# A change to a kernel

A Trainium2 kernel in raw Bass. Each change is traced through the code before it is run; then its result is given, and at the end why.

## The inputs

The reference program's inputs, by name, type and shape:

~~~text
x: float32 [8, 128, 128]
ctx_1024: float32 [8, 128, 128]
L0_attn_c_attn_w: float32 [384, 128]
L0_attn_c_attn_b: float32 [384]
L0_attn_q2l_w: float32 [32, 8]
L0_attn_q2l_b: float32 [32]
L0_attn_kv2l_w: float32 [32, 8]
L0_attn_kv2l_b: float32 [32]
L0_attn_l2o_w: float32 [8, 32]
L0_attn_l2o_b: float32 [8]
L0_attn_wqk_w: float32 [32, 32]
L0_attn_wqk_b: float32 [32]
L0_attn_cproj_w: float32 [128, 128]
L0_attn_cproj_b: float32 [128]
L0_xattn_wq_w: float32 [128, 128]
L0_xattn_wq_b: float32 [128]
L0_xattn_wk_w: float32 [128, 128]
L0_xattn_wk_b: float32 [128]
L0_xattn_wv_w: float32 [128, 128]
L0_xattn_wv_b: float32 [128]
L0_xattn_wo_w: float32 [128, 128]
L0_xattn_wo_b: float32 [128]
L0_ffn_Win: float32 [128, 64]
L0_ffn_bin_: float32 [64]
L0_ffn_W1: float32 [64, 16]
L0_ffn_b1: float32 [64, 16]
L0_ffn_W2: float32 [64, 16]
L0_ffn_b2: float32 [64]
L0_ffn_Wout: float32 [64, 128]
L0_ffn_bout: float32 [128]
L1_attn_pos_phases: float32 [2048, 128]
L1_attn_Wpv: float32 [128, 128]
L1_attn_bpv: float32 [128]
L1_attn_Wk: float32 [128, 128]
L1_attn_bk: float32 [128]
L1_attn_Wkv: float32 [128, 128]
L1_attn_bkv: float32 [128]
L1_attn_Wg1: float32 [256, 128]
L1_attn_bg1: float32 [128]
L1_attn_Wg2: float32 [128, 1]
L1_attn_bg2: float32 [1]
L1_attn_Wb1: float32 [128, 64]
L1_attn_bb1: float32 [64]
L1_attn_Wb2: float32 [64, 2]
L1_attn_bb2: float32 [2]
L1_attn_ln_g: float32 [128]
L1_attn_ln_b: float32 [128]
L1_attn_Wo: float32 [128, 128]
L1_attn_bo: float32 [128]
L1_xattn_wq: float32 [128, 128]
L1_xattn_bq: float32 [128]
L1_xattn_wk: float32 [128, 128]
L1_xattn_bk: float32 [128]
L1_xattn_wv: float32 [128, 128]
L1_xattn_bv: float32 [128]
L1_xattn_wo: float32 [128, 128]
L1_xattn_bo: float32 [128]
L1_ffn_W1: float32 [512, 128]
L1_ffn_b1: float32 [512]
L1_ffn_W2: float32 [128, 512]
L1_ffn_b2: float32 [128]
L2_attn_Wi: float32 [128, 128]
L2_attn_bi: float32 [128]
L2_attn_Wh: float32 [128, 128]
L2_attn_bh: float32 [128]
L2_xattn_WQ: float32 [128, 128]
L2_xattn_WK: float32 [128, 128]
L2_xattn_WV: float32 [128, 128]
L2_xattn_Wout: float32 [128, 128]
L2_xattn_p_param: float32 [128]
L2_xattn_shift: float32 [128]
L2_ffn_Wg: float32 [8, 128]
L2_ffn_W1: float32 [8, 512, 128]
L2_ffn_b1: float32 [8, 512]
L2_ffn_Wo: float32 [128, 256]
L2_ffn_bo: float32 [128]
L3_attn_Wq: float32 [128, 128]
L3_attn_Wk: float32 [128, 128]
L3_attn_Wv: float32 [128, 128]
L3_attn_Wo: float32 [128, 128]
L3_xattn_Wq: float32 [128, 128]
L3_xattn_bq: float32 [128]
L3_xattn_Wk: float32 [128, 128]
L3_xattn_bk: float32 [128]
L3_xattn_Wv: float32 [128, 128]
L3_xattn_bv: float32 [128]
L3_xattn_Wo: float32 [128, 128]
L3_xattn_bo: float32 [128]
L3_ffn_w_gate: float32 [512, 128]
L3_ffn_w_up: float32 [512, 128]
L3_ffn_w_down: float32 [128, 512]
~~~

## The kernel

This version passes the check below. Parts that the changes do not touch are left out, as marked.

~~~python
from contextlib import ExitStack
import numpy as np
import concourse.bass as bass
from concourse import mybir
ALU = mybir.AluOpType
ACT = mybir.ActivationFunctionType
AXIS_X = mybir.AxisListType.X
F32 = mybir.dt.float32
BF16 = mybir.dt.bfloat16
B, T, D = 8, 128, 128
H, HD = 16, 8
HH = H // 2
# ... lines 13 to 56 left out
    def step(self, name):
        assert self.names[self.n] == name, (self.names[self.n], name)
        self.n += 1
        return 1
    def after(self, name):
        return self.base + self.names.index(name) + 1
def build(nc, packs, x_dram, ctx_dram, out_dram):
    with ExitStack() as ctx:
# ... lines 65 to 106 left out
        mask16 = sb("mask16", [128, T], BF16)
# ... lines 108 to 116 left out
        psum = ctx.enter_context(nc.psum_tensor("psum", [128, 8, 512], F32))
        ident = W("C", "identity")
        pe_done, act_done, vec_done, pool_done = (sem(x) for x in ("pe_done", "act_done", "vec_done", "pool_done"))
        P, A, V, G = Steps(), Steps(), Steps(), Steps()
# ... lines 121 to 147 left out
        def bank(n, width=512, rows=128):
# ... lines 149 to 214 left out
        LN = dict(pe=["xT0", "xT1"], act=["root", "xnT0", "xnT1"], vec=["stats", "aggr", "rstd", "xn0", "xn1"])
        def ln_vector(vec, source, target, again=""):
# ... lines 217 to 248 left out
        def keep_busy(pe, n, count):
            for _ in range(count):
                pe.matmul(by_batch(n), ident16[:], over_batches(ident16[:], HB), start=True, stop=True)
        def ln_tensor(pe, busy=14):
            keep_busy(pe, 1, busy)
# ... lines 254 to 294 left out
        bias16 = flat(contextT[:]).bitcast(BF16)
        peaks, p_inv = small[:, 20], small[:, 21, 0:1]
        p_abs, p_sign, p_used, p_moved = (small[:, 16 + j, 0:1] for j in range(4))
        mean_v, mean_z = S(4), S(5)
        turns, red, absolute = (S(6)[:, j] for j in range(3))
        late_half = flat(S(9)[:, HB:B]).bitcast(BF16)
        normed_halves = normedT_padded[:].rearrange("p b t -> p (b t)")[:, 0:B * T].bitcast(BF16)
        stack_at = lambda j: flat_all(scratch[:, j:j + 4]).bitcast(BF16).rearrange("p (q b t) -> p q b t", q=HH, b=B)
        ahead_copies = [(m, slot) for m in range(PARTS) for slot in KEY_PARTS if KEY_PARTS[slot] == m]
        ahead = {
            "L0": dict(n=0, full=S(8), stack=stack_at(10), table=mean_values, parts=(
                ternary["L3"][:, 0:2].rearrange("p a f -> p (a f)"), ternary["L1"][:].rearrange("p a f -> p (a f)"), late_half)),
            "L1": dict(n=1, full=S(17), stack=stack_at(4), table=values, parts=(
                normed_halves[:, 0:B * T], normed_halves[:, B * T:2 * B * T], flat(S(16)[:, HB:B]).bitcast(BF16))),
            "L2": dict(n=2, full=S(19), stack=stack_at(4), table=mean_values, parts=(
                flat(S(16)).bitcast(BF16)[:, 0:B * T], flat(S(16)).bitcast(BF16)[:, B * T:2 * B * T],
                flat(S(18)[:, 0:HB]).bitcast(BF16))),
            "L3": dict(n=3, full=S(14), stack=stack_at(10), table=mean_values, parts=(
                flat(S(15)).bitcast(BF16)[:, 0:B * T], flat(S(15)).bitcast(BF16)[:, B * T:2 * B * T], late_half)),
        }
        def ahead_count(pack, m):
            return PARTS * ahead[pack]["n"] + m + 1
        def as_rows(part):
            return part.rearrange("p (b t) -> p b t", b=B)
        def high_ahead(engine, pack):
            home = ahead[pack]
            engine.tensor_copy(home["parts"][0], flat(home["full"])).then_inc(parts_ahead, 1)
        def rest_ahead(pool, pack):
            home = ahead[pack]
            pool.wait_ge(parts_ahead, ahead_count(pack, 0))
            pool.tensor_tensor(flat(home["full"]), flat(home["full"]), home["parts"][0], ALU.subtract).then_inc(
                pool_done, G.step("ahead_rest"))
        def low_ahead(pool, pack):
            home = ahead[pack]
            pool.wait_ge(parts_ahead, ahead_count(pack, 1))
            pool.tensor_tensor(home["parts"][2], flat(home["full"]), home["parts"][1], ALU.subtract).then_inc(parts_ahead, 1)
        def values_ahead(pool, pack, wait):
            table, vb = head_values(ahead[pack]["table"]), W(pack, "xv_b").rearrange("p (q t d) -> p q t d", t=2, d=HD)
            pool.wait_ge(act_done, A.after(wait))
            for b in range(B):
                last = pool.tensor_tensor(table[:, b], table[:, b], vb, ALU.add)
            last.then_inc(pool_done, G.step("ahead_values"))
        def constant_rows(queue, stack, constant):
            return queue.dma_start(stack[PEAK_SLOT::SLOTS].rearrange("r q b t -> r (q b t)"),
                                   constant[:].unsqueeze(1).broadcast_to([128, B, T]))
        def ones_ahead(queue, pack):
            constant_rows(queue, ahead[pack]["stack"], minus_ones).then_inc(keys_ahead, 16)
        def stack_ahead(queue, pack, copies):
            for m, slot in copies:
                queue.wait_ge(parts_ahead, ahead_count(pack, m))
                queue.dma_start(ahead[pack]["stack"][slot::SLOTS], as_rows(ahead[pack]["parts"][m])).then_inc(
                    keys_ahead, 16)
        def stacked_attention(pack, q, k, scale, q_b=None, k_b=None, wv=None, vb=None, ob=None, values=values,
                              self_attention=False, mask=None, keep=None, bias=None, prepare=False):
            made = [] if wv is None else ["v0", "v1"]
            source = normedT if self_attention else contextT
            n = stages_so_far["all"]
            done = B * n
            done_biased, done_masked = B * stages_so_far["biased"], B * stages_so_far["masked"]
            stages_so_far["all"] += 1
            stages_so_far["biased"] += bias is not None
            stages_so_far["masked"] += mask is not None
            ctx_all = normed
            early = not self_attention
            key_stack = own_stack if self_attention else ahead[pack]["stack"]
            grouped = mask is None and bias is None
            direct = 2
            def placed(b):
                return 16 * (len(range(direct + (direct + b) % 2, B, 2)) * n + (b - direct) // 2 + 1)
            done_grouped = B * stages_so_far["grouped"]
            done_turned = done - done_grouped
            stages_so_far["grouped"] += grouped
            sums, n_mats = small[:, 0], len(ternary_weights)
            c1, c2 = 6.28125, float(2 * np.pi - 6.28125)
            plan(pe=[*(["wsum", "mean"] if prepare else []), *LN["pe"], "q0", "q1"] if early else
                 [*LN["pe"], "q0", "q1", "k", *made, "ahead_k", "ahead_v0", "ahead_v1"],
                 act=([*LN["act"], "qhigh0",
                      *(["mean", "p_abs", "p_sign", "ln", "exp"] if prepare else [])] if early else
                      [*LN["act"], "qhigh0", "khigh"]),
                 vec=([*LN["vec"], *(["wclip", "wrec", "rows0", "rows1", "rows2", "rows3"] if prepare else []),
# ... lines 375 to 382 stand in the diff
                return act.copy(out, source) if bias is None else act.activation(out, source, ACT.Identity, bias=bias)
            def rest(vec, out, source, bias, high):
                return vec.scalar_tensor_tensor(out=out, in0=source, scalar=0.0 if bias is None else bias, in1=high,
                                                op0=ALU.add, op1=ALU.subtract)
            def sums_bank(b):
                return 6 + b % 2 if grouped else 6
            def peaks_bank(b):
                return 6 + b % 2 if grouped and b != 2 else 7
            def tile_of(stack, t, p, b):
                return stack[TILE * t:TILE * t + TILE, p, b]
            def stack_keys_of(queue, m, h, slots):
                if m == 0:
                    queue.wait_ge(act_done, A.after("khigh"))
                elif m == 1:
                    queue.wait_ge(vec_done, V.after("kmid"))
                else:
                    queue.wait_ge(pool_done, G.after("klow"))
                for slot in slots:
                    if KEY_PARTS[slot] == m:
                        queue.dma_start(key_stack[slot::SLOTS, :, HB * h:HB * h + HB], half(key_parts[:, m], h)).then_inc(
                            keys_stacked_second if h else keys_stacked, 16)
            def stack_queries_of(queue, m, h, slots):
                if m == 0 and h == 0:
                    queue.wait_ge(act_done, A.after("qhigh0"))
                else:
                    queue.wait_ge(vec_done, V.after(f"{('qhigh', 'qmid', 'qlow')[m]}{h}"))
                for slot in slots:
                    if QUERY_PARTS[slot] == m:
                        queue.dma_start(query_stack[slot::SLOTS, :, HB * h:HB * h + HB],
                                        half(query_parts[:, m], h)).then_inc(queries_stacked[h], 16)
            def stack_copies(queue, query_slots, key_slots):
                for h in range(2):
                    for m in range(PARTS):
                        stack_queries_of(queue, m, h, query_slots)
                        if not early:
                            stack_keys_of(queue, m, h, key_slots)
            with nc.Block() as block:
                @block.sync
                def _(sync):
                    sync.wait_ge(vec_done, V.after("aggr"))
                    constant_rows(sync, query_stack, zeros).then_inc(queries_stacked[0], 16)
                    if not early:
                        constant_rows(sync, key_stack, minus_ones).then_inc(keys_stacked, 16)
                    stack_copies(sync, (0, 1, 5, 4), (0, 2, 3))
                    if not early:
                        ones_ahead(sync, "L3")
                    for b in range(direct, B):
                        sync.wait_ge(peaks_copied, done + b + 1)
                        sync.dma_start(query_stack[PEAK_SLOT::SLOTS, :, b], peaksT[:, b % 2]).then_inc(
                            peaks_placed[b % 2], 16)
                        if not early:
                            at = TERMS * (b - direct) // (B - direct)
                            stack_ahead(sync, "L3", ahead_copies[at:TERMS * (b + 1 - direct) // (B - direct)])
                @block.tensor
                def _(pe):
                    def k_product():
                        for h in range(2):
                            last = pe.matmul(bank(4 + h), k, half(source, h), start=True, stop=True)
                        last.then_inc(pe_done, P.step("k"))
                    def v_product():
                        for h in range(len(made)):
                            for i in range(HB):
                                last = pe.matmul(by_batch(2 + h)[:, i], source[:, HB * h + i], wv, start=True, stop=True)
                            last.then_inc(pe_done, P.step(f"v{h}"))
                    def products_ahead():
                        for h in range(2):
                            last = pe.matmul(bank(h), W("L3", "xk"), half(contextT, h), start=True, stop=True)
                        last.then_inc(pe_done, P.step("ahead_k"))
                        for h in range(2):
                            pe.wait_ge(vec_done, V.after(f"v{h}"))
                            for i in range(HB):
                                last = pe.matmul(by_batch(2 + h)[:, i], contextT[:, HB * h + i], W("L3", "xv"), start=True,
                                                 stop=True)
                            last.then_inc(pe_done, P.step(f"ahead_v{h}"))
                    def scores(b, h):
                        if b == 0 and h == 0:
                            if early:
                                pe.wait_ge(keys_ahead, 16 * (TERMS + 1) * (ahead[pack]["n"] + 1))
                            else:
                                pe.wait_ge(keys_stacked, 16 * (TERMS + 1))
                        if b == HB and h == 0 and not early:
                            pe.wait_ge(keys_stacked_second, 16 * TERMS)
                        if b == 0 and h == 0:
                            if not early:
                                pe.wait_ge(vec_done, V.after("ahead_k"))
                            pe.wait_ge(act_done, A.after("xnT1"))
                            if mask is not None:
                                pe.wait_ge(vec_done, V.after("mask16"))
# ... lines 471 to 476 left out
                        elif h == 1 and not early:
                            pe.wait_ge(vec_done, V.after("ahead_v1"))
                        elif h == 1 and output["here"] is not None:
                            pe.wait_ge(vec_done, V.after("added1"))
                        for t in range(2):
                            if mask is not None:
                                pe.matmul(by_batch(2 * h + t), ident16[:], over_batches(mask16[:], HB), start=True, stop=False)
# ... lines 484 to 486 left out
                        alone = mask is None and bias is None
# ... lines 488 to 497 left out
                        if b >= 4:
                            pe.wait_ge(sums_taken if grouped else results_made, done + b - 3)
                        pe.matmul(psum[0:128, peaks_bank(b), 2 * T:3 * T], peak_parts[:], ident16[:], start=True,
                                  stop=True).then_inc(peaks_turned, 1)
                    def turned(b, h):
                        if h == 0 and b < direct:
                            pe.wait_ge(peaks_copied, done + b + 1)
                        elif h == 0:
                            pe.wait_ge(peaks_placed[b % 2], placed(b))
                        if b or h:
                            if bias is None:
                                pe.wait_ge(half_probs, 2 * (done + b) + h)
                            else:
                                pe.wait_ge(turned_biased, 2 * (done_biased + b) + h)
                        else:
                            pe.wait_ge(vec_done, V.after("clear"))
                            if prepare:
                                pe.wait_ge(act_done, A.after("mean"))
                        by_product = mask is not None and h == 1
                        if by_product:
                            for t in range(2):
                                pe.matmul(by_batch(4 + t), mask16[:], over_batches(ident16[:], HB), start=True, stop=False)
                        for i in range(HB):
                            for t in range(2):
                                last = pe.matmul(by_batch(4 + t)[:, i],
                                                 tile_of(key_stack, t, HB * h + i, b),
                                                 tile_of(query_stack, t, HB * h + i, b),
                                                 start=not by_product and (b >= direct or i == 0),
                                                 stop=b >= direct and (not by_product or i == HB - 1))
                        if b < direct:
                            for i in range(HB):
                                for t in range(2):
                                    tile, pair = slice(TILE * t, TILE * t + PARTS * HH), HB * h + i
                                    last = pe.matmul(by_batch(4 + t)[:, i],
                                                     peak_rows[tile, pair:pair + 1].broadcast_to([PARTS * HH, T]),
                                                     peaksT[tile, b % 2], start=False, stop=i == HB - 1)
                        last.then_inc(turned_made, 1)
                    def weigh(b, h):
                        if h == 0 and grouped:
                            if b >= 2:
                                pe.wait_ge(sums_taken, done + b - 1)
                            pe.wait_ge(peaks_copied, done + min(b + 3 if b else 2, B))
                        elif h == 0 and b:
                            pe.wait_ge(sums_taken, done + b)
                        if mask is None or h == 1:
                            pe.wait_ge(half_probs, 2 * (done + b) + h + 1)
                        else:
                            pe.wait_ge(first_half_kept, done_masked + b + 1)
                        for t in range(2):
                            for i in range(HB):
                                last = pe.matmul(psum[LAT * i:LAT * i + 2 * (HD + 1), sums_bank(b), h * T:(h + 1) * T],
                                                 values[:, b, 2 * i + h if grouped else HB * h + i, (HD + 1) * t:(HD + 1) * (t + 2)],
                                                 probsT[:, HH * h + HB * t + i], start=t == 0, stop=t == 1)
                        last.then_inc(half_summed, 1)
                    def turn_sums(b):
                        pe.wait_ge(sums_taken, done + b + 1)
                        pe.wait_ge(peaks_copied, done + min(b + 4, B))
                        if b:
                            pe.wait_ge(results_made, done + b)
                        for h in range(2):
                            last = pe.transpose(by_batch(7)[:, h], small_sums[:, h], ident)
                        last.then_inc(sums_turned, 1)
                    pe.wait_ge(loaded["L0_rest" if pack == "L0" else pack], 16)
                    out_tensor(pe)
                    if prepare:
                        pe.wait_ge(weights_summed, 1)
                        pe.matmul(bank(7, n_mats), ones[:, 0:128], sums[:, 0:n_mats], start=True, stop=True).then_inc(
                            pe_done, P.step("wsum"))
                        for h in range(2):
                            last = pe.matmul(bank(4 + h), W("L0", "mean_v"), half(contextT, h), start=True, stop=True)
                        last.then_inc(pe_done, P.step("mean"))
                    ln_tensor(pe)
                    for h in range(2):
                        pe.wait_ge(act_done, A.after(f"xnT{h}"))
                        if prepare and h == 1:
                            pe.wait_ge(vec_done, V.after("wclip"))
                        pe.matmul(bank(6 + h), q, half(normedT, h), start=True, stop=True).then_inc(
                            pe_done, P.step(f"q{h}"))
                    if not early:
                        k_product()
# ... lines 578 to 586 stand in the diff
                    turn_peaks(0)
                    turned(0, 0)
                    scores(2, 0)
                    turn_peaks(1)
                    turned(0, 1)
                    scores(2, 1)
                    weigh(0, 0)
                    scores(3, 0)
                    scores(3, 1)
                    for b in range(1, B):
                        turned(b, 0)
                        if b == 1:
                            turn_peaks(2)
                        if b + 3 < B:
                            scores(b + 3, 0)
                        weigh(b - 1, 1)
                        if b + 2 < B:
                            turn_peaks(b + 2)
                        turned(b, 1)
                        if b + 3 < B:
                            scores(b + 3, 1)
                        if not grouped:
                            turn_sums(b - 1)
                        weigh(b, 0)
                    weigh(B - 1, 1)
                    if not grouped:
                        turn_sums(B - 1)
                @block.scalar
                def _(act):
                    def take_peaks(b):
                        act.wait_ge(peaks_turned, done + b + 1)
                        if b >= direct + 2:
                            act.wait_ge(peaks_placed[b % 2], placed(b - 2))
                        elif b >= 2:
                            act.wait_ge(turned_made, 2 * (done + b) - 2)
                        act.copy(peaksT[0:128, b % 2], psum[0:128, peaks_bank(b), 2 * T:3 * T]).then_inc(
                            peaks_copied, 1)
                    def exponential(b, h):
                        if bias is None:
                            act.wait_ge(turned_made, 2 * (done + b) + h + 1)
                        else:
                            act.wait_ge(turned_biased, 2 * (done_biased + b) + h + 1)
                        if b:
                            act.wait_ge(half_summed, 2 * (done + b) + h - 1)
                        heads = slice(HH * h, HH * h + HH)
                        act.activation(flat(probsT[:, heads]),
                                       banks(4, 2) if bias is None else flat(biased_scores[:, heads]),
                                       ACT.Exp, scale=scale if bias is None else 1.0).then_inc(half_probs, 1)
                    def take_sums(b):
                        act.wait_ge(half_summed, 2 * (done + b) + 2)
                        if b:
                            act.wait_ge(sums_turned, done_turned + b)
                        act.copy(flat(small_sums), bank(6, 2 * T)).then_inc(sums_taken, 1)
                    act.wait_ge(loaded["L0_rest" if pack == "L0" else pack], 16)
                    ln_root(act)
                    if early:
                        act.wait_ge(keys_ahead, 16 * (TERMS + 1) * (ahead[pack]["n"] + 1))
                    ln_scalar(act)
                    act.wait_ge(pe_done, P.after("q0"))
                    part(act, half(query_parts[:, 0], 0), by_batch(6), q_b).then_inc(act_done, A.step("qhigh0"))
                    if not early:
                        act.wait_ge(pe_done, P.after("k"))
                        part(act, key_parts[:, 0], by_batch(4, 2), k_b).then_inc(act_done, A.step("khigh"))
                    stack_copies(act, (3, 2, 7), (4, 1, 5, 7))
                    if prepare:
                        act.wait_ge(pe_done, P.after("mean"))
                        act.activation(mean_v, by_batch(4, 2), ACT.Abs, bias=W("L0", "shift")).then_inc(
                            act_done, A.step("mean"))
                        act.activation(p_abs, W("L0", "p"), ACT.Abs).then_inc(act_done, A.step("p_abs"))
                        act.wait_ge(vec_done, V.after("moved"))
                        act.activation(p_sign, p_moved, ACT.Sign).then_inc(act_done, A.step("p_sign"))
                    act.preload_act_table(ACT.Exp)
                    take_peaks(0)
                    for b in range(B):
                        exponential(b, 0)
                        if b < 2:
                            take_peaks(b + 1)
                        if b and b + 2 < B:
                            take_peaks(b + 2)
                        if b and not grouped:
# ... lines 667 to 678 left out
                def _(pool):
                    if not early:
                        pool.wait_ge(vec_done, V.after("krest"))
                        pool.wait_ge(vec_done, V.after("kmid"))
# ... lines 683 to 687 left out
                    if not early:
                        pool.wait_ge(vec_done, V.after("ahead_k"))
# ... lines 690 to 713 left out
                def _(vec):
                    def key_parts_steps():
                        vec.wait_ge(act_done, A.after("khigh"))
                        rest(vec, key_rest, by_batch(4, 2), k_b, key_parts[:, 0]).then_inc(vec_done, V.step("krest"))
                        vec.wait_ge(vec_done, V.after("krest"))
                        vec.tensor_copy(key_parts[:, 1], key_rest).then_inc(vec_done, V.step("kmid"))
                    def query_parts_steps(h):
                        high, mid, low = (half(query_parts[:, m], h) for m in range(PARTS))
                        left = half(query_rest, h)
                        if h:
                            vec.wait_ge(pe_done, P.after("q1"))
                            if q_b is None:
                                ins = vec.tensor_copy(high, by_batch(6 + h))
                            else:
                                ins = vec.tensor_scalar(high, by_batch(6 + h), q_b, None, ALU.add)
                            ins.then_inc(vec_done, V.step("qhigh1"))
                            vec.wait_ge(vec_done, V.after("qhigh1"))
                        else:
                            vec.wait_ge(act_done, A.after("qhigh0"))
                        rest(vec, left, by_batch(6 + h), q_b, high).then_inc(vec_done, V.step(f"qrest{h}"))
                        vec.wait_ge(vec_done, V.after(f"qrest{h}"))
                        vec.tensor_copy(mid, left).then_inc(vec_done, V.step(f"qmid{h}"))
                        vec.wait_ge(vec_done, V.after(f"qmid{h}"))
                        vec.tensor_tensor(low, left, mid, ALU.subtract).then_inc(vec_done, V.step(f"qlow{h}"))
# ... lines 738 to 747 left out
                    def take_values():
                        for h in range(len(made)):
# ... lines 750 to 753 left out
                    def take_ahead():
                        vec.wait_ge(pe_done, P.after("ahead_k"))
                        vec.tensor_scalar(ahead["L3"]["full"], by_batch(0, 2), W("L3", "xk_b"), None, ALU.add).then_inc(
                            vec_done, V.step("ahead_k"))
# ... lines 758 to 788 left out
                        recs = row_rec[:].rearrange("p (h k t) -> p h k t", h=2, t=2)
                        scaled = scaled_sums.rearrange("p (k h t d) -> p h k t d", h=2, t=2, d=HD)
                        vec.wait_ge(half_summed, 2 * (done + b) + 2)
                        vec.transpose(flat(small_sums), bank(sums_bank(b), 2 * T)).then_inc(sums_taken, 1)
                        vec.wait_ge(sums_taken, done + b + 1)
                        vec.reciprocal(recs, sums[:, :, :, HD:2 * HD + 2:HD + 1]).then_inc(sums_inverted, 1)
                        vec.wait_ge(sums_inverted, done + b + 1)
                        for h in range(2):
                            last = vec.tensor_tensor(
                                scaled[:, h], sums[:, h, :, 0:2 * HD + 2].rearrange("p k (t c) -> p k t c", t=2)[:, :, :, 0:HD],
                                recs[:, h].unsqueeze(3).broadcast_to([128, HB, 2, HD]), ALU.mult)
                        last.then_inc(sums_scaled, 1)
                        vec.wait_ge(sums_scaled, done_grouped + b + 1)
                        vec.transpose(ctx_all[:, b], scaled_sums).then_inc(results_made, 1)
                    def normalise(b):
                        sums = bank(7, 2 * T).rearrange("p (q c) -> p q c", c=LAT)
                        recs = row_rec[:].rearrange("p (q t) -> p q t", t=2)
                        vec.wait_ge(sums_turned, done_turned + b + 1)
                        if b:
                            vec.wait_ge(results_made, done + b)
                        vec.reciprocal(recs, sums[:, :, HD:2 * HD + 2:HD + 1]).then_inc(sums_inverted, 1)
                        vec.wait_ge(sums_inverted, done + b + 1)
                        vec.tensor_tensor(
                            ctx_all[:, b].rearrange("p (q t d) -> p q t d", t=2, d=HD),
                            sums[:, :, 0:2 * HD + 2].rearrange("p q (t c) -> p q t c", t=2)[:, :, :, 0:HD],
                            recs.unsqueeze(3).broadcast_to([128, HH, 2, HD]), ALU.mult).then_inc(results_made, 1)
                    def chain(ins, name):
                        ins.then_inc(vec_done, V.step(name))
                        vec.wait_ge(vec_done, V.after(name))
                    def sum_weights():
                        for p in ("L1", "L3"):
                            vec.wait_ge(loaded[p], 16)
                        for m, (p, name) in enumerate(ternary_weights):
                            last = vec.tensor_reduce(sums[:, m:m + 1], W(p, name), AXIS_X, ALU.add,
                                                     apply_absolute_value=True)
                        last.then_inc(weights_summed, 1)
                    def scale_weights():
                        vec.wait_ge(pe_done, P.after("wsum"))
                        chain(vec.tensor_scalar(weight_scales[:, 0:n_mats], bank(7, n_mats), 1.0 / (FF * D), 1e-5,
                                                ALU.mult, ALU.max), "wclip")
                        vec.reciprocal(weight_inverses[:, 0:n_mats], weight_scales[:, 0:n_mats]).then_inc(
                            vec_done, V.step("wrec"))
                    def weights_and_phases():
                        ts, stt = vec.tensor_scalar, vec.scalar_tensor_tensor
                        ts(p_moved, W("L0", "p"), 0.0005, None, ALU.add).then_inc(vec_done, V.step("moved"))
                        chain(ts(turns, W("L1", "phases"), float(1 / (2 * np.pi)), ROUND, ALU.mult, ALU.add), "p0")
                        chain(ts(turns, turns, ROUND, None, ALU.subtract), "p1")
                        chain(stt(out=red, in0=turns, scalar=-c1, in1=W("L1", "phases"), op0=ALU.mult, op1=ALU.add), "p2")
                        chain(stt(out=red, in0=turns, scalar=-c2, in1=red, op0=ALU.mult, op1=ALU.add), "p3")
                        ts(red, red, PI_BELOW, -PI_BELOW, ALU.min, ALU.max).then_inc(vec_done, V.step("p4"))
                    def means(b):
                        ts, tt = vec.tensor_scalar, vec.tensor_tensor
                        if b == 0:
                            vec.wait_ge(act_done, A.after("p_sign"))
                            chain(ts(p_abs, p_abs, 0.001, 100.0, ALU.max, ALU.min), "pclip")
                            chain(tt(p_used, p_abs, p_sign, ALU.mult), "p")
                            vec.reciprocal(p_inv, p_used).then_inc(vec_done, V.step("pinv"))
                        if b == 1:
                            ts(mean_v, mean_v, 1e-10, None, ALU.max).then_inc(vec_done, V.step("vclip"))
                        if b == 3:
                            vec.wait_ge(act_done, A.after("ln"))
                            chain(ts(mean_z, mean_z, p_used, None, ALU.mult), "z")
                        if b == 4:
                            vec.tensor_reduce(peaks, mean_z, AXIS_X, ALU.max).then_inc(vec_done, V.step("peak"))
                        if b in (5, 6):
                            h = b - 5
                            vec.wait_ge(vec_done, V.after("peak"))
                            tt(half(mean_z, h), half(mean_z, h),
                               half(peaks, h).unsqueeze(2).broadcast_to([128, HB, T]),
                               ALU.subtract).then_inc(vec_done, V.step(f"less{h}"))
                    if prepare:
                        sum_weights()
                    ln_vector(vec, residual, normed)
                    if prepare:
                        scale_weights()
                        peak_rows_steps()
                    if bias is not None:
                        vec.wait_ge(loaded[pack], 16)
                        vec.tensor_scalar(bias16, bias, 1.0 / scale, None, ALU.mult).then_inc(
                            vec_done, V.step("bias16"))
# ... lines 869 to 879 stand in the diff
                    for b in range(2):
                        largest(b, 0)
                        largest(b, 1)
                    for b in range(B):
                        more = b + 3 < B
                        if bias is not None:
                            bias_turned(b, 0)
                        if b == 0:
                            largest(2, 0)
                        if b and more:
                            largest(b + 3, 0)
                        if mask is not None:
                            keep_allowed(b)
                        if bias is not None:
                            bias_turned(b, 1)
                        if b == 0:
                            largest(2, 1)
                            largest(3, 0)
                            largest(3, 1)
                        elif more:
                            largest(b + 3, 1)
                        if b:
                            (normalise_grouped if grouped else normalise)(b - 1)
                        if prepare:
                            means(b)
                    (normalise_grouped if grouped else normalise)(B - 1)
        value_bias = small[:, 22, 0:1]
        def latent_stage(scale, causal):
            q_mapped, k_rot = scratch[:, 0:4], scratch[:, 4:8]
            qkT = scratch[:, 8:10]
            context, joined_parts, joined = probsT[:, 0:B], probsT[:, B:B + GROUPS], probsT[:, B + GROUPS]
            joined_bias = small[:, 0, 0:GROUPS]
            ctx_all = normed
            sides = [("q", 0), ("k", 0), ("k", 1), ("q", 1)]
            units = [(x, h, s, j) for x, h in sides for s in ("lat", "swap") for j in range(2)]
            unit_banks = [(0, 2, 4)[u % 3] for u in range(12)] + [6, 2, 4, 6]
            weight_of = {"qlat": "q_lat", "qswap": "q_swap", "klat": "kv_lat", "kswap": "k_swap"}
            bias_of = {"qlat": "q_lat_b", "qswap": "q_swap_b", "klat": "kv_lat_b", "kswap": "k_swap_b"}
            aheads = ["ahead_k0", "ahead_k1", "ahead_v0", "ahead_v1"]
            home = ahead["L0"]
            def turned_part(x, s, j):
                return S((10 if x == "q" else 16) + 2 * j + (s == "swap"))
            def pair_of(table, j, h):
                return table[:, 2 * j:2 * j + 2, HB * h:HB * h + HB]
            def unit_name(u):
                x, h, s, j = units[u]
                return f"{x}{h}{s}{j}"
            plan(pe=[*LN["pe"], "qx0", "kx0", "u0", "u1", "qx1", "kx1", *[f"u{u}" for u in range(2, 7)], "map0", "map1",
                     "u7", "u8", "u9", "map2", "map3", *[f"u{u}" for u in range(10, 16)], "parts", "ctxT0", "ctxT1",
                     "joined", "v", *[f"map{g}" for g in range(4, 8)], *aheads],
                 act=[*LN["act"], "qx0", "kx0", "qx1", "kx1", *[f"map{g}" for g in range(4)], "parts", "ctx0", "ctx1",
                      "joined", "v", *[f"map{g}" for g in range(4, 8)], *aheads],
                 vec=[*LN["vec"], *[unit_name(u) for u in range(16)]],
                 pool=["q00", "q01", "k00", "k01", "k10", "k11", "q10", "q11", "bias", "ahead_rest", "ahead_values"])
            with nc.Block() as block:
                @block.sync
                def _(sync):
                    sync.dma_start(residual[:], x_dram.rearrange("b t d -> t b d")).then_inc(loaded["x"], 16)
                    sync.dma_start(weights["C"][:], packs["C"]).then_inc(loaded["C"], 16)
                    first = where["L0", "l2o"][0]
                    sync.dma_start(weights["L0"][:, 0:first], packs["L0"][:, 0:first]).then_inc(loaded["L0"], 16)
                    sync.dma_start(context, ctx_dram.rearrange("b t d -> t b d")).then_inc(loaded["ctx"], 16)
                    sync.dma_start(weights["L0"][:, first:], packs["L0"][:, first:]).then_inc(loaded["L0_rest"], 16)
                    for p in ("L1", "L2", "L3"):
                        sync.dma_start(weights[p][:], packs[p]).then_inc(loaded[p], 16)
                    stack_ahead(sync, "L0", ahead_copies)
                    ones_ahead(sync, "L0")
                @block.gpsimd
                def _(pool):
                    def add(x, h, j):
                        pool.wait_ge(vec_done, V.after(f"{x}{h}swap{j}"))
                        lat, swap = turned_part(x, "lat", j), turned_part(x, "swap", j)
                        if x == "q":
                            pool.tensor_tensor(lat, lat, swap, ALU.add).then_inc(pool_done, G.step(f"{x}{h}{j}"))
                        else:
                            pool.tensor_tensor(pair_of(k_rot, j, h), lat.rearrange("p (g b) t -> p g b t", g=2),
                                               swap.rearrange("p (g b) t -> p g b t", g=2), ALU.add).then_inc(
                                pool_done, G.step(f"{x}{h}{j}"))
                    def mask_keys(b):
                        for g in range(GROUPS):
# ... lines 960 to 994 left out
                    values_ahead(pool, "L0", "ahead_v1")
# ... lines 996 to 1307 left out
        def hinge_ffn():
# ... lines 1309 to 1311 left out
            plan(pe=[*LN["pe"], "s", "meanT", "o0", "o1"],
                 act=[*LN["act"], "s", *[f"h{i}" for i in range(steps)], "mean_values", "sin_p", "abs_p", "cos_p"],
                 vec=[*LN["vec"], *[f"g{i}" for i in range(steps)], "r0", "r1"], pool=["bias"])
# ... lines 1315 to 1387 left out
        def phase_memory():
# ... lines 1389 to 1397 left out
            plan(pe=[*LN["pe"], "pv", "keys", "hidden", "kv", "branch", "gate", "l0", "l1", "ahead_k", "ahead_v", "turn", "lnT", "out"],
                 act=[*LN["act"], "pv", "keys", "hidden", "branch", "kv", "abs_k", "sin_k", "cos_k", "gates", "l1",
                      "ahead_k", "ahead_v", "log", "root", "w_pos", "w_kv", "tokens", "root2", "ln"],
                 vec=[*LN["vec"], "const", "carry", "cv", "cm", "sv", "k0", "angle", "sm", "pc", "ps", "p", *ternary_steps("L1"),
                      "g", "gmax", "vg", "wc", "wm", "diff", "ws", "wn", "ks", "k", "bp", "bk", "b",
                      *[x + "2" for x in LN["vec"]], "r0", "r1"],
                 pool=["bias", "input", "ahead_rest", "kc", "wr", "ahead_values"])
            with nc.Block() as block:
                @block.tensor
                def _(pe):
# ... lines 1408 to 1428 left out
                    product(6, w("xk"), contextT).then_inc(pe_done, P.step("ahead_k"))
                    pe.wait_ge(act_done, A.after("ahead_k"))
# ... lines 1431 to 1446 left out
                def _(act):
# ... lines 1448 to 1473 left out
                    act.wait_ge(pe_done, P.after("ahead_k"))
                    act.activation(home["parts"][0], banks(6, 2), ACT.Identity, bias=w("xk_b")).then_inc(parts_ahead, 1)
                    act.activation(flat(home["full"]), banks(6, 2), ACT.Identity, bias=w("xk_b")).then_inc(
                        act_done, A.step("ahead_k"))
# ... lines 1478 to 1498 left out
                def _(pool):
# ... lines 1500 to 1504 left out
                    pool.wait_ge(act_done, A.after("ahead_k"))
# ... lines 1506 to 1581 left out
        def quantised_ffn(pack, gated):
# ... lines 1583 to 1607 left out
            plan(pe=["xqT0", "xqT1",
# ... lines 1609 to 1611 left out
                 vec=[*LN["vec"], "amax", "aclip", "inv", "sx", "x0", "xq0", "x1", "xq1", "scales", "scales2", *vec_names,
# ... lines 1613 to 1615 left out
            with nc.Block() as block:
# ... lines 1617 to 1694 left out
                def _(pe):
                    out_tensor(pe)
                    keep_busy(pe, 1, 24)
# ... lines 1698 to 1797 left out
        def recurrence():
# ... lines 1799 to 1802 left out
            plan(pe=["ahead_k", *LN["pe"], "inputs", "hT"], act=["root", "ahead_k", "xnT0", "xnT1"],
                 vec=[*LN["vec"], *ternary_steps("L3"), "r"], pool=["ahead_rest"])
            with nc.Block() as block:
# ... lines 1806 to 1813 left out
                def _(pe):
# ... lines 1815 to 1817 left out
                    last.then_inc(pe_done, P.step("ahead_k"))
# ... lines 1819 to 1832 left out
                    def step(t):
                        pe.wait_ge(state_made, t)
                        for j in range(4):
                            last = pe.matmul(banks(2, 2)[32 * j:32 * j + 32, t * B:(t + 1) * B],
                                             W("L2", "wh", 32 * j, 32), states[:, t - 1], start=False, stop=True,
                                             skip_group_check=True)
                        last.then_inc(sum_made, 1)
# ... lines 1840 to 1849 left out
                def _(pool):
                    pool.wait_ge(act_done, A.after("ahead_k"))
# ... lines 1852 to 1861 left out
                def _(act):
                    ln_root(act)
                    act.wait_ge(pe_done, P.after("ahead_k"))
                    act.copy(flat(home["full"]), banks(4, 2)).then_inc(act_done, A.step("ahead_k"))
# ... lines 1866 to 1868 left out
                    def step(t):
                        if t:
                            act.wait_ge(sum_made, t)
                        act.activation(states[:, t], banks(2, 2)[:, t * B:(t + 1) * B],
                                       ACT.Tanh).then_inc(state_made, 1)
# ... lines 1874 to 1879 left out
        def experts_ffn():
# ... lines 1881 to 1903 left out
            plan(pe=[*LN["pe"], "gate", "h0", "h1", "h2", "wT", "h3", "c0",
# ... lines 1905 to 1907 left out
                 act=[*LN["act"], "exp", "s0", "s1", "s2", "wT", *[f"s{u}" for u in range(3, len(order))]],
                 vec=[*LN["vec"], *gates, *weighted,
# ... lines 1910 to 2066 left out
        stage(lambda: (
            stacked_attention("L3", W("L3", "sq"), W("L3", "sk"), HD ** -0.5, wv=W("L3", "sv"), self_attention=True,
                              mask=W("L3", "sparse"), keep=W("L3", "keep")),
# ... lines 2070 to 2205 left out
~~~

## The check

Each version is built for the chip and then run in the instruction-level simulator with its race detector on. The run must end, and the outputs must be finite and agree with the reference within bounds. A version can fail by a data race, a semaphore race, a deadlock, NaN or inf, wrong values, a read of memory that it has not written, or a refusal by the build. The simulator fills memory that was never written with NaN and refuses most reads of bytes that still belong to an earlier tile.

## Change 1, to the kernel above

~~~diff
--- before.py
+++ after.py
@@ -375,8 +375,8 @@
                       *(["bias16"] if bias is not None else []), "qrest0", "qmid0", "qlow0", "qhigh1", "qrest1", "qmid1", "qlow1", "clear",
                       *(["moved", "p0", "p1", "p2", "p3", "p4", "pclip", "p", "pinv", "vclip",
                          "z", "peak", "less0", "less1"] if prepare else [])] if early else
-                      [*LN["vec"], "qrest0", "qmid0", "qlow0", "krest", "kmid", "qhigh1", "qrest1", "qmid1", "qlow1",
-                       "mask16", *made, "ahead_k", "ahead_v0", "ahead_v1", "clear"]),
+                      [*LN["vec"], "qrest0", "qmid0", "qlow0", "krest", "kmid", *made, "ahead_k", "ahead_v0", "ahead_v1",
+                       "mask16", "qhigh1", "qrest1", "qmid1", "qlow1", "clear"]),
                  pool=[*([] if early else ["klow"]), *(["bias"] if ob is not None else []),
                        *([] if early else ["ahead_rest"])])
             def part(act, out, source, bias):
@@ -578,9 +578,9 @@
                         v_product()
                         pe.wait_ge(act_done, A.after("xnT1"))
                         products_ahead()
-                        keep_busy(pe, 7, 20)
+                        keep_busy(pe, 5, 6)
                     else:
-                        keep_busy(pe, 1, 32)
+                        keep_busy(pe, 1, 20)
                     for b in range(2):
                         scores(b, 0)
                         scores(b, 1)
@@ -869,11 +869,11 @@
                     query_parts_steps(0)
                     if not early:
                         key_parts_steps()
-                    query_parts_steps(1)
                     if not early:
-                        vec.tensor_copy(mask16[:], mask).then_inc(vec_done, V.step("mask16"))
                         take_values()
                         take_ahead()
+                        vec.tensor_copy(mask16[:], mask).then_inc(vec_done, V.step("mask16"))
+                    query_parts_steps(1)
                     vec.memset(bank(6, 2 * T), 0.0).then_inc(vec_done, V.step("clear"))
                     if prepare:
                         weights_and_phases()
~~~

### Trace

1. Hunks in order.
   - Plan list for `vec` (self-attention branch): `*made`, `ahead_k`, `ahead_v0`, `ahead_v1` and `mask16` now precede `qhigh1`, `qrest1`, `qmid1`, `qlow1`. The `vec_done` thresholds shift.
   - PE: `keep_busy(pe, 7, 20)` becomes `keep_busy(pe, 5, 6)`, so the scratch bank moves from 7 to 5. In the early branch the bank 1 count goes from 32 to 20.
   - Vector body: `take_values`, `take_ahead` and the `mask16` copy move ahead of `query_parts_steps(1)`. This touches PSUM banks 0 to 3 and 7, `values`, the L3 `full` tile, `mask16` and `query_rest` half 1.

2. Does the plan match the issued steps? `Steps.step` asserts the order.
   - Non-early body: LN, `qrest0 qmid0 qlow0`, `krest kmid`, then values (`v0 v1`), `ahead_k` with the unseen remainder of `take_ahead`, `mask16`, `qhigh1 qrest1 qmid1 qlow1`, `clear`. The list has this order.
   - Early: `query_parts_steps(0)` then `(1)` with the two `if not early` blocks empty, so `qlow0, qhigh1` stay adjacent as listed. No assertion fires, and `after` recomputes every threshold from the same list.

3. Bank 5 as scratch: who still reads it?
   - `k_product` fills banks 4 and 5. ScalarE reads them for `khigh`, and VectorE for `krest` through `by_batch(4, 2)`.
   - PE reaches `keep_busy(pe, 5, 6)` after `products_ahead`, which waits `V.after("v0")` and `V.after("v1")`. `v1` comes after `krest` and `kmid`, and vec waits `V.after("krest")` before issuing `kmid`. `krest` itself waited for `A.after("khigh")`. Both readers are complete.

4. Does bank 5 garbage leak into later results?
   - `turned(0, 0)` writes banks 4 and 5 with `start=True` at i = 0. The Trainium skill's PSUM page says such a matmul clears the bank's written bits in the quadrants it writes, then overwrites.
   - For i = 1..3 the bits are clear, so those columns overwrite too. For b = 2 and later every i starts afresh. Nothing leaks.

5. Bank 7: `q1` lands there, and its readers `qhigh1` and `qrest1` now run late. Which write can overtake them?
   - The old filler would have, since `v1` no longer implies `qrest1`; it has moved away.
   - The next write is `turn_peaks(0)`, with `peaks_bank(0)` = 7 because a mask makes `grouped` false. It multiplies `peak_parts`, derived from `largest(0, ...)`. Vec issues those after `query_parts_steps(1)` and the `clear` memset, and `qmid1` waits for `qrest1`. The exact wait sits in lines 488 to 497, unseen and unchanged. With peaks produced by vec, their data wait implies `qrest1`.

6. Bank 6: `clear` is still last of the preparation steps, after `qrest0` and the ScalarE read behind `qhigh0`. `turned(0, 0)` waits `V.after("clear")`, and `weigh` follows it. No conflict.

7. Banks 0 to 3: `scores(0, 0)` waits `ahead_k` and `mask16`. Now `mask16` lies beyond `ahead_v1`, a stronger wait than before. h = 1 waits `ahead_v1`. The mask copy is complete before PE reads it. Query rows for batches 0 to 3 come from half 0; half 1 stacking waits `V.after` of the new numbers, so batches 4 to 7 merely arrive later.

8. Can the new order form a cycle?
   - ScalarE and sync queues block in `stack_copies` at h = 1 on `qhigh1`, which now follows the `ahead` steps. Vec needs PE `v0`, `v1`, `ahead_k` and `ahead_v`.
   - PE needs `xnT1`, done before `qhigh0`, and `vec` `v0` and `v1`. It never needs the blocked DMAs for these. The planned act steps end at `khigh`, before the block. Pool needs `krest`, `kmid`, then `ahead_k`. The printed chain is acyclic; the rest of `take_ahead` is left out.

9. Does any tile written earlier now share bytes with the half 1 query data?
   - `take_ahead` writes S(14); the L3 parts lie in S(15) and S(9)[:, HB:B]; the stack is at 10 to 13. Pool can start the L3 remainder before `qlow1`.
   - Where `query_rest` and `query_parts` live is left out, so overlap cannot be shown. The printed order once guarding it against Pool's writes was `qlow1` before `ahead_k`, and that is gone. This is the residual risk.

10. The early filler in bank 1 has only fewer identical matmuls, with no semaphore attached. Correctness does not depend on the count.

11. Forecast: no printed line yields a fault. The riskiest new access is the filler in bank 5, closed by `pe.wait_ge(vec_done, V.after(f"v{h}"))` with `krest` earlier in the vec order. The unseen placement of `query_rest` against S(14), S(15) and S(9) remains; a clash would appear as a race. A pass is expected.

Verdict before the run: it passes the check (chance of passing: 77 in 100).

### Result

The version passed the check. It also gave the right result on a Trainium2 chip.

## Why change 1 passed

A near version failed with a data race:

~~~text
PsumBankConflict: PSUM bank conflict (core 0): DVE READ(psum) and the earlier PE WRITE(psum) both use PSUM bank 7, partitions 0-31, and nothing orders them: the earlier instruction is PE instruction #2777 and engine DVE is only synchronized with PE instructions through #2771.
Prior Instruction I-6839 :  PE Matmult out=[dt.float32@psum_set+3584:[[4096, 128], [1, 512]]] in=[dt.bfloat16@ident16_set:[[128, 128], [0, 4], [1, 128]], dt.bfloat16@ident16_set:[[128, 128], [1, 128]]] start_tensor_calc=True stop_tensor_calc=True tile_size=(128, 128) tile_position=(0, 0) 
[cut]
~~~

From that version to this one:

~~~diff
--- before.py
+++ after.py
@@ -579,5 +579,5 @@
                         pe.wait_ge(act_done, A.after("xnT1"))
                         products_ahead()
-                        keep_busy(pe, 7, 6)
+                        keep_busy(pe, 5, 6)
                     else:
                         keep_busy(pe, 1, 20)
~~~

The riskiest place is the filler's bank. The product `q1` lies in bank 7 through `bank(6 + h)`, and VectorE reads it in `qhigh1` and `qrest1`. This change moves `query_parts_steps(1)` behind `take_values()`, `take_ahead()` and `mask16`. Before it, `pe.wait_ge(vec_done, V.after(f"v{h}"))` in `products_ahead` also covered `qrest1`, because `v0` and `v1` came later in VectorE's order; that protected `keep_busy(pe, 7, 20)`. Now `v1` precedes `qhigh1`, so the same wait says nothing about bank 7.

The near version kept `keep_busy(pe, 7, 6)`. Its message names a PE matmul from `ident16` at offset 3584, which is 7 × 512, against a DVE read of bank 7, with nothing ordering them. The DVE read is likely `qhigh1` or `qrest1`. The filler could also overwrite `q1` before it is read.

`keep_busy(pe, 5, 6)` uses a bank whose readers have finished. `krest` waited for `A.after("khigh")`, VectorE waits for `V.after("krest")` before `kmid`, and `v1` comes after both. The deciding rule comes from the message and the Trainium skill's PSUM page: two engines' accesses to one bank and quadrant must be ordered. A chip run of the near version: not run.

The trace in hindsight. The forecast was right. Steps 3 and 5 decided it: bank 5's readers are finished at `v1`, and bank 7's no longer are.

Step 4 has one false statement: "For b = 2 and later every i starts afresh". With the mask and h = 1, `by_product` is true, so `start=not by_product and ...` is false for every i; the `mask16` matmul with `start=True` opens each bank instead. The conclusion that nothing leaks survives.

Step 5's wait for `turn_peaks(0)` rested on left-out lines, as did step 8's rest of `take_ahead` and step 9's placement of `query_rest`. The pass settles those doubts for the simulator: no race, no deadlock. The separate chip run gave the right result.

To carry over. When consumer steps on one engine are moved behind a step that another engine waits for, recheck which reads that wait still covers, and check every scratch or filler write after it against the PSUM bank of the moved reads.
